# A change to a kernel

A Trainium2 kernel in raw Bass. Each change is traced through the code before it is run; then its result is given, and at the end why.

## The inputs

From the reference program:

~~~python
kernel_name = 'mk_vit_tower_cls_d4_tok_img256_r4_1f2343'
~~~

The reference program's inputs, by name, type and shape:

~~~text
x: float32 [2, 64, 128, 64]
cls_tok: float32 [1, 1, 64]
L0_tok_W: float32 [64, 1152]
L0_attn_Wqkv: float32 [64, 192]
L0_attn_Wproj: float32 [64, 64]
L0_attn_bproj: float32 [64]
L0_attn_ln_g: float32 [64]
L0_attn_ln_b: float32 [64]
L0_attn_Wg1: float32 [64, 16]
L0_attn_bg1: float32 [16]
L0_attn_Wg2: float32 [16, 64]
L0_attn_bg2: float32 [64]
L0_ffn_gate_w: float32 [64, 8]
L0_ffn_gate_b: float32 [8]
L0_ffn_w1: float32 [8, 64, 256]
L0_ffn_b1: float32 [8, 256]
L0_ffn_w2: float32 [8, 256, 64]
L0_ffn_b2: float32 [8, 64]
L1_attn_gamma: float32 [64]
L1_attn_beta: float32 [64]
L1_attn_Wq: float32 [64, 256]
L1_attn_Wk: float32 [64, 256]
L1_attn_Wv: float32 [64, 256]
L1_attn_Wg: float32 [64, 256]
L1_attn_bg: float32 [256]
L1_attn_Wo: float32 [256, 64]
L1_attn_bo: float32 [64]
L1_ffn_Wg: float32 [64, 8]
L1_ffn_bg: float32 [8]
L1_ffn_W1: float32 [8, 64, 128]
L1_ffn_b1: float32 [8, 128]
L1_ffn_W2: float32 [8, 128, 64]
L1_ffn_b2: float32 [8, 64]
L2_attn_dt: float32 [64, 16]
L2_attn_B_w: float32 [16, 64]
L2_attn_C_w: float32 [64, 16]
L2_attn_conv_w: float32 [64, 1, 4]
L2_attn_conv_b: float32 [64]
L2_attn_in_w: float32 [128, 64]
L2_attn_in_b: float32 [128]
L2_attn_out_w: float32 [64, 64]
L2_attn_out_b: float32 [64]
L2_attn_gamma: float32 [64]
L2_attn_beta: float32 [64]
L2_ffn_router_w1: float32 [64, 32]
L2_ffn_router_b1: float32 [32]
L2_ffn_router_w2: float32 [32, 6]
L2_ffn_router_b2: float32 [6]
L2_ffn_expert_w1: float32 [6, 64, 64]
L2_ffn_expert_b1: float32 [6, 64]
L2_ffn_expert_w2: float32 [6, 64, 64]
L2_ffn_expert_b2: float32 [6, 64]
L2_ffn_expert_w3: float32 [6, 64, 64]
L2_ffn_expert_b3: float32 [6, 64]
L3_attn_position_states: float32 [1, 2048, 64]
L3_attn_W_in: float32 [256, 64]
L3_attn_conv_w: float32 [128, 4]
L3_attn_conv_b: float32 [128]
L3_attn_W_x: float32 [48, 128]
L3_attn_W_dt: float32 [128, 16]
L3_attn_b_dt: float32 [128]
L3_attn_A_log: float32 [128, 16]
L3_attn_Dp: float32 [128]
L3_attn_W_out: float32 [64, 128]
L3_attn_W_lin: float32 [64, 64]
L3_attn_b_lin: float32 [64]
L3_attn_ln1_g: float32 [64]
L3_attn_ln1_b: float32 [64]
L3_attn_W_exp: float32 [128, 64]
L3_attn_b_exp: float32 [128]
L3_attn_W_sq: float32 [64, 128]
L3_attn_b_sq: float32 [64]
L3_attn_ln2_g: float32 [64]
L3_attn_ln2_b: float32 [64]
L3_ffn_Wg: float32 [64, 8]
L3_ffn_bg: float32 [8]
L3_ffn_bias: float32 [8]
L3_ffn_W1: float32 [8, 64, 128]
L3_ffn_b1: float32 [8, 128]
L3_ffn_W2: float32 [8, 128, 64]
L3_ffn_b2: float32 [8, 64]
~~~

## The kernel

This version passes the check below. Parts that the changes do not touch are left out, as marked.

~~~python
import concourse.bass as bass
from concourse import mybir
from contextlib import ExitStack
F32 = mybir.dt.float32
BF16 = mybir.dt.bfloat16
F32R = mybir.dt.float32r
ALU = mybir.AluOpType
ACT = mybir.ActivationFunctionType
AX = mybir.AxisListType
NB = 2
D = 64
P = NB * D
NTOK = 1025
NCH, CH = 3, 342
TP = NCH * CH
NT, TT = 9, 114
NV, NN = 64, 16
CAPACITY = 321
EPS = 1e-5
LAST = NTOK - (NCH - 1) * CH
# ... lines 21 to 27 stand in the diff
    [("a1_g", 1), ("a1_b", 1), ("a1_wq", 256), ("a1_wk", 256), ("a1_wv", 256), ("a1_wg", 512), ("a1_bg", 2),
     ("a1_wo", 128), ("a1_bo", 1), ("tdiff", 128), ("f1_gate", 16), ("f1_gbias", 16), ("f1_b2", 128)],
# ... lines 30 to 48 left out
class Steps:
    def __init__(self, sem):
        self.sem = sem
        self.n = 0
    def mark(self, instruction):
        self.n += 1
        instruction.then_inc(self.sem, 1)
        return self.n
    def settle(self, engine, instruction):
        engine.wait_ge(self.sem, self.mark(instruction))
class Chip:
    def __init__(self, nc, ctx):
        self.nc, self.ctx = nc, ctx
        def sb(name, shape, dt=F32):
            return ctx.enter_context(nc.sbuf_tensor(name, shape, dt))
# ... lines 64 to 77 stand in the diff
    def sem(self, name):
        return self.nc.alloc_semaphore(name)
# ... lines 80 to 92 left out
    def w(self, name, rows=128, first=0, cols=None, row0=0):
        at, n = COL[name]
        return self.small[row0:row0 + rows, at + first:at + first + (n - first if cols is None else cols)]
    def need(self, engine, group):
        engine.wait_ge(self.small_loaded[group], 16)
def chunk(t, c):
    return t[:, c * CH:(c + 1) * CH]
def chunks(t):
    return t.rearrange("p (c n) -> p c n", n=CH)
def norm_tensor(chip, k, src, ready=None):
    nc, pe = chip.nc, chip.nc.tensor
# ... lines 104 to 125 stand in the diff
        act_func_set_id=table_set, name=nc.get_next_instruction_name(), engine=mybir.EngineType.Activation))
def norm_scalar(chip, k, twice=False):
    nc, a = chip.nc, chip.nc.scalar
    eps = chip.w("eps", first=1 if twice else 0, cols=1)
# ... lines 130 to 136 stand in the diff
                             scale=1.0 + EPS if twice else 1.0).then_inc(chip.ln_log, 1)
        a.wait_ge(chip.ln_log, NCH * k + c + 1)
        nc.scalar.activation(chunk(chip.rs, c), chunk(chip.sq, c), ACT.Exp,
                             scale=-0.5).then_inc(chip.ln_rstd, 1)
def tokenise(chip, x, xedge, tokw, cls2, small):
    nc = chip.nc
    with ExitStack() as ctx:
        def sb(name, shape):
            return ctx.enter_context(nc.sbuf_tensor(name, shape, F32))
# ... lines 146 to 180 left out
        def _(pe):
            pe.wait_ge(s_w, 16)
            chip.need(pe, 0)
            dft = chip.w("dft", rows=18)
            for d in range(D):
                for half in range(2):
                    last = nc.tensor.matmul(pw[64 * half:64 * half + 64, 8 * d:8 * d + 8], tw[:, d, :],
                                            dft[:, 8 * half:8 * half + 8], start=True, stop=True)
            last.then_inc(s_wp, 1)
            pe.wait_ge(s_wl, 1)
            pe.wait_ge(s_e, 16)
            for r in range(4):
                last = nc.tensor.matmul(pe_edge, wl[:, r].rearrange("p t d -> p (t d)"),
                                        xe[:, :, :].rearrange("p b v -> p (b v)"), start=(r == 0), stop=(r == 3))
            last.then_inc(s_edge, 1)
            for b in range(NB):
                for j in range(2):
                    pe.wait_ge(s_x[b][j], 16)
                    for r in range(4):
                        last = nc.tensor.matmul(chip.psum[:, 2 * b + j, :], wl[:, r].rearrange("p t d -> p (t d)"),
                                                xt[:, b, 8 * j:8 * j + 8, r, :], start=(r == 0), stop=(r == 3))
                    last.then_inc(s_conv, 1)
        @block.vector
        def _(v):
            nc.vector.memset(chip.h[:, NTOK:TP], 0.0).then_inc(s_hi, 1)
            v.wait_ge(s_wp, 1)
            nc.vector.tensor_copy(wl[:, :, :, :], pw.rearrange("p (d t r) -> p r t d", t=2, r=4)).then_inc(s_wl, 1)
            for b in range(NB):
                hv = chip.h[64 * b:64 * b + 64, 1:NTOK].rearrange("p (v n) -> p n v", n=NN)
                v.wait_ge(s_lo, 2 * b + 2)
                for n0, n1, src in ((0, 7, chip.psum[64:128, 2 * b, NV:8 * NV]),
                                    (7, 15, chip.psum[64:128, 2 * b + 1, :])):
                    nc.vector.tensor_tensor(hv[:, n0:n1, :], src.rearrange("p (m v) -> p m v", v=NV),
                                            hv[:, n0:n1, :], ALU.add).then_inc(s_hi, 1)
# ... lines 215 to 218 left out
def linear_attention(chip):
    nc = chip.nc
    k_ln = chip.next_norm()
    with ExitStack() as ctx:
        def sb(name, shape):
            return ctx.enter_context(nc.sbuf_tensor(name, shape, F32))
        xn, ke, q, g = sb("xn", [P, TP]), sb("ke", [P, TP]), sb("q", [P, TP]), sb("g", [P, TP])
        vt, kt = sb("vt", [TT, NT, 128]), sb("kt", [TT, NT, 128])
        hg = sb("hg", [32, TP])
        kmax, nmax, ksum, kinv = sb("kmax", [P, NCH]), sb("nmax", [P, 1]), sb("ksum", [P, NCH]), sb("kinv", [P, 2])
        rs2, sq2 = sb("rs2", [P, TP]), sb("sq2", [P, TP])
        cx = sb("cx", [P, 128])
        (s_r2, s_k, s_xn, s_g1, s_hg, s_g2, s_v, s_vt, s_nmax, s_ke, s_q, s_qs, s_kt, s_kts, s_cx, s_cxs, s_o,
         s_og, s_p) = (chip.stage_sem("a0_" + n) for n in (
             "rstd2", "k", "xn", "gate1", "gate1_act", "gate2", "v", "v_sb", "neg_max", "kexp", "q", "q_sb",
             "kt", "kt_sb", "context", "context_sb", "out", "gated", "proj"))
        s_step = chip.stage_sem("a0_dve_step")
# ... lines 236 to 238 left out
        pa, pb, pc = chip.pa, chip.pb, chip.pc
        @block.tensor
        def _(pe):
            norm_tensor(chip, k_ln, chip.h)
            chip.need(pe, 1)
            for c in range(NCH):
                pe.wait_ge(chip.ln_out, NCH * k_ln + c + 1)
                nc.tensor.matmul(pa[:, c, 0:CH], chip.w("a0_wk"), chunk(chip.xl, c), start=True, stop=True).then_inc(s_k, 1)
            pe.wait_ge(s_r2, NCH)
            for j in range(NT):
                last = nc.tensor.matmul(pb[0:TT, j // 3, 128 * (j % 3):128 * (j % 3) + 128],
                                        chip.xl[:, TT * j:TT * j + TT], chip.w("a0_wv"), start=True, stop=True)
            last.then_inc(s_v, 1)
# ... lines 252 to 262 left out
            for j in range(NT):
                last = nc.tensor.transpose(pb[0:TT, j // 3, 128 * (j % 3):128 * (j % 3) + 128],
                                           ke[:, TT * j:TT * j + TT], chip.w("ident"))
            last.then_inc(s_kt, 1)
# ... lines 267 to 274 left out
            for j in range(NT):
                last = nc.tensor.matmul(pc[:, 0, 0:128], kt[:, j, :], vt[:, j, :], start=(j == 0), stop=(j == NT - 1))
            last.then_inc(s_cx, 1)
# ... lines 278 to 285 left out
        def _(act):
            norm_scalar(chip, k_ln)
            for c in range(NCH):
# ... lines 289 to 291 left out
                nc.scalar.activation(chunk(rs2, c), chunk(sq2, c), ACT.Exp, scale=-0.5).then_inc(s_r2, 1)
            act.wait_ge(s_nmax, 1)
            for c in range(NCH):
                n = LAST if c == NCH - 1 else CH
                nc.scalar.activation(ke[:, c * CH:c * CH + n], pa[:, c, 0:n], ACT.Exp, bias=nmax[:, :],
                                     accum_out=ksum[:, c:c + 1]).then_inc(s_ke, 1)
            for c in range(NCH):
                act.wait_ge(s_g1, c + 1)
                nc.scalar.activation(hg[:, c * CH:(c + 1) * CH], pc[0:32, c % 2, 0:CH], ACT.Gelu,
                                     bias=chip.w("a0_bg1", rows=32)).then_inc(s_hg, 1)
# ... lines 302 to 304 left out
            for c in range(NCH):
                act.wait_ge(s_g2, c + 1)
                nc.scalar.activation(chunk(g, c), pc[:, c % 2, 0:CH], ACT.Sigmoid,
                                     bias=chip.w("a0_bg2")).then_inc(s_gate, 1)
# ... lines 309 to 315 stand in the diff
                n = LAST if c == NCH - 1 else CH
                last = steps.mark(nc.vector.reduce_max(kmax[:, c:c + 1], pa[:, c, 0:n], AX.X))
            v.wait_ge(s_step, last)
# ... lines 319 to 325 stand in the diff
            v.wait_ge(s_v, 1)
            nc.vector.tensor_copy(vt[:, :, :].rearrange("p (c j) n -> p c j n", c=3), pb[0:TT, :, 0:384].rearrange("p c (j n) -> p c j n", n=128)
# ... lines 328 to 335 left out
            nc.vector.scalar_tensor_tensor(cx[:, :], pc[:, 0, 0:128], kinv[:, 1:2], chip.w("a0_mask"),
# ... lines 337 to 341 left out
            for c in range(NCH):
                v.wait_ge(s_p, c + 1)
                nc.vector.scalar_tensor_tensor(chunk(chip.h, c), pb[:, c, 0:CH], chip.w("a0_bproj"),
                                               chunk(chip.h, c), ALU.add, ALU.add).then_inc(s_step, 1)
def route_vector(chip, steps, r, kind, n_e, group_bias2, s):
# ... lines 347 to 370 left out
    def spread():
        nc.vector.tensor_tensor(r["d"][:, :, :], lg[:, :, :], over_experts(m1), ALU.subtract).then_inc(s["d"], 1)
# ... lines 373 to 432 left out
HS_RING = 3
LEAD = 2
BARRED_WORD = (40 + 127) << 7
def experts2(chip, name, slab, group, n_e, hc, func, kind):
    nc = chip.nc
    k_ln = chip.next_norm()
# ... lines 439 to 446 left out
    with ExitStack() as ctx:
        def sb(nm, shape, dt=F32):
            return ctx.enter_context(nc.sbuf_tensor(nm, shape, dt))
# ... lines 450 to 468 left out
        pa, pb, pc = chip.pa, chip.pb, chip.pc
# ... lines 470 to 486 left out
        def _(pe):
# ... lines 488 to 510 left out
            def first(i, n):
# ... lines 512 to 516 left out
                for b in range(NB):
                    out = hidden[m % 2][:, b, 0:CH]
                    for part in range(2):
                        last = nc.tensor.matmul(out, wsp[:, k, part, 128 * h:128 * h + 128], chunk(xsp[:, b], c),
                                                start=(part == 0), stop=(part == 1 and weighted))
                    if not weighted:
                        last = nc.tensor.matmul(out, sel(i, k, b), chunk(r["rows16"][0:sel_rows], c), start=False, stop=True)
                last.then_inc(s["first"], 1)
                if weighted:
                    pe.wait_ge(s["spread_sb"], 2 * nu * i + m + 1)
                    nc.tensor.matmul(gate_bank[m % 2][:, 0:CH], sel(i, k, 0), chunk(r["rows16"][0:sel_rows], c),
                                     start=True, stop=True).then_inc(s["spread"], 1)
            def second(i, n):
# ... lines 530 to 536 left out
                for b in range(NB):
                    last = nc.tensor.matmul(out[64 * b:64 * b + 64, 0:CH], second_w[:, k, 64 * h:64 * h + 64], hs[:, n % HS_RING, b, :],
                                            start=weighted, stop=weighted, skip_group_check=True)
                last.then_inc(s["second"], 1)
# ... lines 541 to 555 left out
        def _(act):
            norm_scalar(chip, k_ln)
            act.wait_ge(chip.ln_out, NCH * (k_ln + 1))
            for b in range(NB):
                half = slice(64 * b, 64 * b + 64)
                nc.scalar.activation(xsp[half, b], chip.xl[half, :], ACT.Copy).then_inc(s["high"], 1)
# ... lines 562 to 567 left out
            with act.Fori(0, pairs) as i:
                for n in range(2 * nu):
                    k, c, h = unit(n)
                    if weighted:
                        act.wait_ge(s["spread"], 2 * nu * i + n + 1)
# ... lines 573 to 579 left out
                    nc.scalar.activation(hs[:, n % HS_RING], hidden[n % 2][:, :, 0:CH], func,
                                         bias=col(k, h)).then_inc(s["act"], 1)
            if kind == "switch":
                for c in range(NCH):
                    act.wait_ge(s["prob"], c + 1)
                    nc.scalar.activation(chunk(probs, c), pb[:, c, 0:CH], ACT.Copy).then_inc(s["prob_sb"], 1)
# ... lines 586 to 592 stand in the diff
            for b in range(NB):
                own, other = slice(64 * b, 64 * b + 64), slice(64 - 64 * b, 128 - 64 * b)
                nc.vector.tensor_tensor(xsp[other, b], chip.xl[own, :], xsp[own, b].bitcast(F32),
                                        ALU.subtract).then_inc(s["low"], 1)
            v.wait_ge(s["rows"], 1)
            if kind == "switch":
# ... lines 599 to 603 left out
                steps.settle(v, nc.vector.tensor_scalar(thr[:, :], pc[0:e2, 0, 0:1], -1.0, float(CAPACITY), ALU.mult, ALU.add))
# ... lines 605 to 607 left out
                nc.vector.tensor_scalar(r["rows16"][0:e2, :], cnt[:, :], 1.0, None, ALU.subtract).then_inc(s["rows_sb"], 1)
            else:
# ... lines 610 to 613 left out
                else:
                    nc.vector.tensor_copy(chunks(r["rows"][0:k_rows]), pb[0:k_rows, :, 0:CH]).then_inc(s["rows_sb"], 1)
                    nc.vector.tensor_scalar(chunks(r["rows16"][0:k_rows]), pb[0:k_rows, :, 0:CH], 1.0, None,
                                            ALU.subtract).then_inc(s["rows_sb"], 1)
# ... lines 618 to 622 left out
            def split_weights(i, k):
# ... lines 624 to 626 left out
                nc.vector.tensor_tensor(wsp[:, k, 1], of_expert(i, k, 0, hid), wsp[:, k, 0].bitcast(F32),
                                        ALU.subtract).then_inc(s["wsplit"], 1)
# ... lines 629 to 672 left out
def row_attention(chip):
    nc = chip.nc
    k_ln = chip.next_norm()
# ... lines 676 to 678 left out
    with ExitStack() as ctx:
        def sb(name, shape):
            return ctx.enter_context(nc.sbuf_tensor(name, shape, F32))
# ... lines 682 to 684 left out
        prod = sb("a1prod", [P, NB, hc])
# ... lines 686 to 689 left out
        s_mn, s_t, s_ts, s_g, s_gs, s_a, s_red, s_d, s_att, s_wa, s_gp, s_gate, s_o, s_og, s_y, s_h, s_step = (
# ... lines 691 to 693 left out
        pa, pb, pc = chip.pa, chip.pb, chip.pc
        units = [(s, k, c) for s in range(NB) for k in range(2) for c in range(NCH)]
        @block.tensor
        def _(pe):
            norm_tensor(chip, k_ln, chip.h)
            chip.need(pe, 2)
            for j in range(NT):
                pe.wait_ge(s_mn, 4)
                last = nc.tensor.transpose(pa[0:TT, j // 3, 128 * (j % 3):128 * (j % 3) + 128],
                                           mn[:, TT * j:TT * j + TT], chip.w("ident"))
            last.then_inc(s_t, 1)
# ... lines 705 to 713 left out
            for j in range(NT):
                last = nc.tensor.matmul(pc[:, 0, 0:128], mt[:, j, :], mt[:, j, :], start=(j == 0), stop=(j == NT - 1))
            last.then_inc(s_g, 1)
# ... lines 717 to 736 left out
            for s in range(NB):
                for c in range(NCH):
                    for k in range(2):
                        pe.wait_ge(s_og, 6 * s + 3 * k + c + 1)
                        last = nc.tensor.matmul(pa[64 * s:64 * s + 64, c, 0:CH], chip.w("a1_wo", first=64 * k, cols=64),
                                                g[:, s, k, c * CH:(c + 1) * CH], start=(k == 0), stop=(k == 1))
                    last.then_inc(s_y, 1)
        @block.scalar
        def _(act):
            norm_scalar(chip, k_ln, twice=True)
            chip.need(act, 2)
            for u, (s, k, c) in enumerate(units):
                if u == 3:
                    act.wait_ge(s_g, 1)
                    nc.scalar.activation(gram[:, :], pc[:, 0, 0:128], ACT.Copy).then_inc(s_gs, 1)
                if u == 9:
                    act.wait_ge(s_d, 1)
                    nc.scalar.activation(att[:, :, :], pc[:, 1, 0:NB * n_heads].rearrange("p (s h) -> p s h", s=NB),
                                         ACT.Sigmoid, scale=scale).then_inc(s_att, 1)
                act.wait_ge(s_gp, u + 1)
                nc.scalar.activation(g[:, s, k, c * CH:(c + 1) * CH], pb[:, u % 3, 0:CH], ACT.Sigmoid,
                                     bias=chip.w("a1_bg", first=k, cols=1)).then_inc(s_gate, 1)
# ... lines 759 to 765 stand in the diff
                nc.vector.tensor_scalar(chunk(mn, c), chunk(chip.xl, c), chip.w("a1_g"), chip.w("a1_b"),
                                        ALU.mult, ALU.add).then_inc(s_mn, 1)
            v.wait_ge(s_mn, 3)
            nc.vector.memset(mn[:, NTOK:TP], 0.0).then_inc(s_mn, 1)
# ... lines 770 to 772 left out
            for s in range(NB):
                v.wait_ge(s_a, s + 1)
                steps.settle(v, nc.vector.tensor_tensor(prod[:, s, :], pa[:, s, 0:hc], chip.w("a1_wk"), ALU.mult))
            nc.vector.tensor_reduce(red[:, :, :], prod[:, :, :].rearrange("p s (h c) -> p s h c", c=c_head), AX.X,
                                    ALU.add).then_inc(s_red, 1)
            v.wait_ge(s_att, 1)
            for s in range(NB):
                last = nc.vector.tensor_tensor(wa[:, s, :].rearrange("p (h c) -> p h c", c=c_head),
                                               chip.w("a1_wv").rearrange("p (h c) -> p h c", c=c_head),
                                               att[:, s, :].unsqueeze(2).to_broadcast([P, n_heads, c_head]), ALU.mult)
            last.then_inc(s_wa, 1)
            for u, (s, k, c) in enumerate(units):
# ... lines 785 to 787 left out
                nc.vector.tensor_tensor(gs, pc[:, u % 2, 0:CH], gs, ALU.mult).then_inc(s_og, 1)
# ... lines 789 to 792 left out
def scan_attention(chip):
    nc = chip.nc
    k_ln = chip.next_norm()
    ns = 32
    with ExitStack() as ctx:
        def sb(name, shape):
            return ctx.enter_context(nc.sbuf_tensor(name, shape, F32))
# ... lines 800 to 804 left out
        acc, col = sb("a2acc", [P, 2 * NCH]), sb("a2col", [P, 6])
        s_xp, s_xps, s_res, s_ress, s_conv, s_da, s_das, s_db, s_y, s_y2, s_y2s, s_p, s_o, s_m, s_negm, s_sq, s_v, s_vl, s_rs, s_h, s_step = (
# ... lines 807 to 810 left out
        pa, pb, pc = chip.pa, chip.pb, chip.pc
        @block.tensor
        def _(pe):
            norm_tensor(chip, k_ln, chip.h)
            chip.need(pe, 3)
            for c in range(NCH):
                pe.wait_ge(chip.ln_out, NCH * k_ln + c + 1)
                nc.tensor.matmul(pa[:, c, 0:CH], chip.w("a2_wxp"), chunk(chip.xl, c), start=True, stop=True).then_inc(s_xp, 1)
            for c in range(NCH):
                nc.tensor.matmul(pb[:, c, 0:CH], chip.w("a2_wres"), chunk(chip.xl, c), start=True, stop=True).then_inc(s_res, 1)
# ... lines 821 to 836 left out
            nc.tensor.matmul(pc[:, 0, 0:NCH], chip.w("chmean"), acc[:, 0:NCH], start=True, stop=True).then_inc(s_m, 1)
            pe.wait_ge(s_sq, 1)
            nc.tensor.matmul(pc[:, 1, 0:1], chip.w("chmean"), col[:, 1:2], start=True, stop=True).then_inc(s_v, 1)
        @block.scalar
        def _(act):
            norm_scalar(chip, k_ln)
            for c in range(NCH):
                act.wait_ge(s_xp, c + 1)
                nc.scalar.activation(xp[:, 3 + c * CH:3 + (c + 1) * CH], pa[:, c, 0:CH], ACT.Identity,
                                     bias=chip.w("a2_bxp")).then_inc(s_xps, 1)
            for c in range(NCH):
                act.wait_ge(s_da, c + 1)
                nc.scalar.activation(da[:, c * CH:(c + 1) * CH], pa[0:ns, c, 0:CH], ACT.Exp).then_inc(s_das, 1)
            for c in range(NCH):
# ... lines 851 to 857 stand in the diff
            act.wait_ge(s_vl, 1)
            nc.scalar.activation(col[:, 3:4], col[:, 2:3], ACT.Exp, scale=-0.5).then_inc(s_rs, 1)
        @block.vector
        def _(v):
# ... lines 862 to 868 stand in the diff
                a = c * CH
# ... lines 870 to 898 left out
            nc.vector.tensor_reduce(col[:, 0:1], pc[:, 0, 0:NCH], AX.X, ALU.add, negate=True).then_inc(s_negm, 1)
# ... lines 900 to 903 left out
            nc.vector.tensor_tensor(chip.h[:, 0:NTOK], chip.h[:, 0:NTOK], o[:, 0:NTOK], ALU.add).then_inc(s_h, 1)
def experts3(chip, slab):
    nc = chip.nc
    k_ln = chip.next_norm()
# ... lines 908 to 910 left out
    with ExitStack() as ctx:
        def sb(nm, shape, dt=F32):
            return ctx.enter_context(nc.sbuf_tensor(nm, shape, dt))
# ... lines 914 to 922 left out
        pa, pb, pc = chip.pa, chip.pb, chip.pc
# ... lines 924 to 933 left out
        def _(pe):
            norm_tensor(chip, k_ln, chip.h)
            chip.need(pe, 3)
            for c in range(NCH):
                pe.wait_ge(chip.ln_out, NCH * k_ln + c + 1)
                nc.tensor.matmul(pa[0:64, c, 0:CH], chip.w("f2_rw1"), chunk(chip.xl, c), start=True, stop=True).then_inc(s["router"], 1)
            pe.wait_ge(s["router_sb"], NCH)
            for j in range(NT):
                last = nc.tensor.matmul(pc[0:TT, 1, e2 * j:e2 * j + e2], rh[:, TT * j:TT * j + TT],
                                        chip.w("f2_gate", rows=64), start=True, stop=True)
            last.then_inc(s["logits"], 1)
            pe.wait_ge(s["gates"], 1)
            for j in range(NT):
                last = nc.tensor.transpose(pb[0:k_rows, j // 3, TT * (j % 3):TT * (j % 3) + TT], r["tg"][:, j, :],
                                           chip.w("ident", rows=TT, cols=TT))
            last.then_inc(s["rows"], 1)
# ... lines 950 to 970 left out
            def pair(i, last_pair):
                for n in range(2 * nu):
# ... lines 973 to 978 left out
                    nc.tensor.matmul(pa[:, c, 0:CH], ws[:, k, 256:384], hg[:, n % ring, :], start=False, stop=False,
                                     skip_group_check=True).then_inc(s["third"], 1)
# ... lines 981 to 988 left out
        def _(act):
            norm_scalar(chip, k_ln)
            for c in range(NCH):
                act.wait_ge(s["router"], c + 1)
                nc.scalar.activation(rh[:, c * CH:(c + 1) * CH], pa[0:64, c, 0:CH], ACT.Relu,
                                     bias=chip.w("f2_rb1", rows=64)).then_inc(s["router_sb"], 1)
            route_scalar(chip, r, "probs", s)
            act.sem_inc(s["act"], ring)
            with act.Fori(0, pairs) as i:
                for n in range(2 * nu):
# ... lines 999 to 1001 left out
                    nc.scalar.activation(h1[:, n % ring, :], pc[:, n % ring, 0:CH], ACT.Relu,
                                         bias=ws[:, k, 384:385]).then_inc(s["act"], 1)
# ... lines 1004 to 1010 stand in the diff
            nc.vector.tensor_copy(chunks(r["rows"][:, :]), pb[0:k_rows, :, 0:CH]).then_inc(s["rows_sb"], 1)
# ... lines 1012 to 1026 left out
def mamba(chip, selbc):
    nc = chip.nc
    k_ln, k_ln1, k_ln2 = chip.next_norm(), chip.next_norm(), chip.next_norm()
    n_s = 16
    with ExitStack() as ctx:
        def sb(name, shape, dt=F32):
            return ctx.enter_context(nc.sbuf_tensor(name, shape, dt))
        sel = sb("a3sel", [128, n_s * 2 * 128], BF16)
        xs = sb("a3xs", [128, NB, 3 + TP])
        xc, z, dt, u = (sb("a3" + n, [128, NB, TP]) for n in ("xc", "z", "dt", "u"))
# ... lines 1037 to 1040 left out
        bcp = sb("a3bcp", [128, NB, TP], BF16)
        an, ddp = sb("a3an", [128, n_s]), sb("a3ddp", [128, 128])
        da, hst, cs, pr = (sb("a3" + n, [128, 2, TP]) for n in ("da", "hst", "cs", "pr"))
        dbx = sb("a3dbx", [128, 2, TP])
        m1 = sb("a3m1", [P, TP])
        r1, n1 = sb("a3r1", [P, TP]), sb("a3n1", [P, TP])
        names = ("sel_loaded", "xs", "xs_sb", "z", "z_sb", "conv", "xc", "dbl", "dbl_sb", "dt", "abs", "exp", "log",
                 "dt_pos", "dt_done", "parts", "aexp", "a", "dp", "u", "b_spread", "c_spread", "da", "dbx", "scan",
                 "c_sb", "prod", "summed", "start", "yo", "wout", "wout_sb", "wlin", "r1", "n1", "up", "up_sb",
                 "down", "r2", "n2", "h", "step")
        s = {x: chip.stage_sem("a3_" + x) for x in names}
        block = ctx.enter_context(nc.Block())
# ... lines 1053 to 1058 stand in the diff
        @block.tensor
        def _(pe):
            norm_tensor(chip, k_ln, chip.h)
            chip.need(pe, 4)
            pe.wait_ge(chip.ln_out, NCH * (k_ln + 1))
            for b, c in bc:
                nc.tensor.matmul(bank[b][:, c, 0:CH], chip.w("a3_win", first=128 * b, cols=128), chunk(chip.xl, c),
                                 start=True, stop=True).then_inc(s["xs"], 1)
            for n, (b, c) in enumerate(bc):
                pe.wait_ge(s["xs_sb"], n + 1)
                nc.tensor.matmul(bank[b][:, c, 0:CH], chip.w("a3_win", first=256 + 128 * b, cols=128),
                                 chunk(chip.xl, c), start=True, stop=True).then_inc(s["z"], 1)
            for n, (b, c) in enumerate(bc):
                pe.wait_ge(s["z_sb"], n + 1)
                pe.wait_ge(s["xc"], b + 1)
                nc.tensor.matmul(bank[b][0:48, c, 0:CH], chip.w("a3_wx"), chunk(xc[:, b], c), start=True,
                                 stop=True).then_inc(s["dbl"], 1)
            for n, (b, c) in enumerate(bc):
# ... lines 1077 to 1079 left out
            pe.wait_ge(s["sel_loaded"], 16)
            pe.wait_ge(s["parts"], 2)
# ... lines 1082 to 1107 stand in the diff
                    nc.tensor.matmul(pa[:, c, 0:CH], ddp[:, :], chunk(xc[:, b], c), start=True, stop=False,
# ... lines 1109 to 1118 stand in the diff
                                 start=True, stop=True).then_inc(s["wout"], 1)
            for c in range(NCH):
# ... lines 1121 to 1132 stand in the diff
        @block.scalar
        def _(act):
            norm_scalar(chip, k_ln)
            chip.need(act, 4)
            nc.scalar.activation(an[:, :], chip.w("a3_alog"), ACT.Exp).then_inc(s["aexp"], 1)
            for n, (b, c) in enumerate(bc):
# ... lines 1139 to 1141 left out
            for n, (b, c) in enumerate(bc):
                act.wait_ge(s["z"], n + 1)
                nc.scalar.activation(chunk(z[:, b], c), bank[b][:, c, 0:CH], ACT.Silu).then_inc(s["z_sb"], 1)
            for b in range(NB):
                act.wait_ge(s["conv"], b + 1)
                nc.scalar.activation(xc[:, b], xc[:, b], ACT.Silu).then_inc(s["xc"], 1)
            for n, (b, c) in enumerate(bc):
                act.wait_ge(s["dbl"], n + 1)
                nc.scalar.activation(chunk(dbl[:, b], c), bank[b][0:48, c, 0:CH], ACT.Copy).then_inc(s["dbl_sb"], 1)
            for b in range(NB):
                act.wait_ge(s["dt"], NCH * (b + 1))
                nc.scalar.activation(chunks(t1[:, b]), bank[b][:, :, 0:CH], ACT.Abs, bias=chip.w("a3_bdt")).then_inc(s["abs"], 1)
# ... lines 1154 to 1157 left out
            for b in range(NB):
                act.wait_ge(s["exp"], b + 1)
                nc.scalar.activation(da[:, b], t1[:, b], ACT.Ln, bias=chip.w("eps", first=2, cols=1)).then_inc(s["log"], 1)
            act.wait_ge(s["a"], 1)
            act.wait_ge(s["dt_done"], NB)
            act.sem_inc(s["c_sb"], 2)
            for b in range(NB):
                with act.Fori(0, n_s // 2) as i:
                    for k in range(2):
                        g = n_s * b + k
                        act.wait_ge(s["scan"], 2 * i + g + 1)
                        nc.scalar.activation(da[:, k], dt[:, b], ACT.Exp, scale=an[:, bass.ds(2 * i + k, 1)]
                                             ).then_inc(s["da"], 1)
                        act.wait_ge(s["prod"], 2 * i + g + 1)
                        for c in range(NCH):
                            act.wait_ge(s["c_spread"], 6 * i + 3 * g + c + 1)
                            nc.scalar.activation(chunk(cs[:, k], c), pc[:, (3 * k + c) % 2, 0:CH], ACT.Copy
                                                 ).then_inc(s["c_sb"], 1)
            for c in range(NCH):
# ... lines 1177 to 1183 stand in the diff
            norm_scalar(chip, k_ln2)
        @block.gpsimd
        def _(pool):
            pool.sem_inc(s["prod"], 2)
            for b in range(NB):
                with pool.Fori(0, n_s // 2) as i:
                    for k in range(2):
                        g = n_s * b + k
                        pool.wait_ge(s["scan"], 2 * i + g + 1 + 2)
                        pool.wait_ge(s["c_sb"], 6 * i + 3 * g + 3 + 2)
                        pool.wait_ge(s["summed"], 2 * i + g + 1)
                        nc.gpsimd.tensor_tensor(pr[:, k], hst[:, k], cs[:, k], ALU.mult).then_inc(s["prod"], 1)
        @block.vector
        def _(v):
# ... lines 1198 to 1204 stand in the diff
            nc.vector.tensor_scalar(an[:, :], an[:, :], -1.0, None, ALU.mult).then_inc(s["a"], 1)
            for b in range(NB):
                v.wait_ge(s["xs_sb"], NCH * (b + 1))
                steps.settle(v, nc.vector.tensor_scalar(xc[:, b], xs[:, b, 0:TP], chip.w("a3_convw", cols=1),
                                                        chip.w("a3_convb"), ALU.mult, ALU.add))
                for k in range(1, 4):
                    i = nc.vector.scalar_tensor_tensor(xc[:, b], xs[:, b, k:k + TP], chip.w("a3_convw", first=k, cols=1),
                                                       xc[:, b], ALU.mult, ALU.add)
# ... lines 1213 to 1217 left out
            steps.settle(v, nc.vector.tensor_copy(bcp[0:32], dbl[0:32]))
            steps.settle(v, nc.vector.tensor_tensor(rem[:, :, :], dbl[0:32], bcp[0:32], ALU.subtract))
# ... lines 1220 to 1222 left out
            nc.vector.tensor_copy(bcp[64:96], rem[:, :, :]).then_inc(s["parts"], 1)
# ... lines 1224 to 1242 left out
            v.sem_inc(s["summed"], 2)
            v.sem_inc(s["dbx"], 1)
            for b in range(NB):
                with v.Fori(0, n_s // 2) as i:
                    for k in range(2):
                        g = n_s * b + k
# ... lines 1249 to 1254 left out
                        v.wait_ge(s["prod"], 2 * i + g + 1)
                        nc.vector.tensor_tensor_scan(hst[:, k], da[:, k], dbx[:, k], 0.0, ALU.mult, ALU.add
                                                     ).then_inc(s["scan"], 1)
                v.wait_ge(s["summed"], n_s * (b + 1) + 2)
                nc.vector.tensor_tensor(chunks(u[:, b]), pa[:, :, 0:CH], chunks(z[:, b]), ALU.mult).then_inc(s["yo"], 1)
            for c in range(NCH):
# ... lines 1261 to 1281 stand in the diff
        work = [
            lambda: tokenise(chip, t["x"], t["xedge"], t["tokw"], t["cls2"], t["small"]),
# ... lines 1284 to 1295 left out
        s_out = chip.sem("out_written")
        with nc.Block() as block:
            @block.sync
            def _(sp):
                sp.dma_start(out, chip.h[:, 0:NTOK]).then_inc(s_out, 16)
                sp.wait_ge(s_out, 16)
def pack(i):
# ... lines 1303 to 1305 left out
    def put(name, a, row0=0):
        at, n = COL[name]
        a = np.asarray(a)
        if a.ndim == 1:
            a = a[:, None]
        assert a.shape[1] == n, (name, a.shape)
        small[row0:row0 + a.shape[0], at:at + n] = a
    def bd(w):
        w = np.asarray(w)
        z = np.zeros((2 * w.shape[0], 2 * w.shape[1]), f)
        z[:w.shape[0], :w.shape[1]] = w
        z[w.shape[0]:, w.shape[1]:] = w
        return z
    def two(v):
        return np.concatenate([np.asarray(v), np.asarray(v)])
    def one_seq(w):
        w = np.asarray(w)
        return bd(w)
# ... lines 1324 to 1326 left out
    ang = 2 * np.pi * k * p / 16
    dft = np.concatenate([np.cos(ang), -np.sin(ang)], 0) / 4
# ... lines 1329 to 1334 stand in the diff
    put("a0_wq", bd(wqkv[:, 0:64]))
    put("a0_wk", bd(wqkv[:, 64:128]))
    put("a0_wv", bd(wqkv[:, 128:192]))
    put("a0_wproj", bd(i["L0_attn_Wproj"]))
    put("a0_wg1", bd(i["L0_attn_Wg1"]))
    put("a0_wg2", bd(i["L0_attn_Wg2"]))
    put("a0_mask", np.kron(np.eye(16), np.ones((8, 8))).astype(f))
# ... lines 1342 to 1348 left out
    def parts(b2, n):
        return np.concatenate([bd(b2)] * n, 0)
# ... lines 1351 to 1353 left out
    sel = np.zeros((2, 128), f)
# ... lines 1355 to 1499 left out
~~~

## The check

Each version is built for the chip and then run in the instruction-level simulator with its race detector on. The run must end, and the outputs must be finite and agree with the reference within bounds. A version can fail by a data race, a semaphore race, a deadlock, NaN or inf, wrong values, a read of memory that it has not written, or a refusal by the build. The simulator fills memory that was never written with NaN and refuses most reads of bytes that still belong to an earlier tile.

## Change 1, to the kernel above

~~~diff
--- before.py
+++ after.py
@@ -21,7 +21,7 @@
 SERIES_BELOW = 2.0 ** -6
 FLT_MAX = 3.4028234663852886e38
 GROUPS = [
-    [("dft", 16), ("mean", 128), ("eps", 3), ("ident", 128)],
+    [("dft", 16), ("mean", 128), ("centre", 128), ("eps", 3), ("ident", 128)],
     [("a0_wk", 128), ("a0_wq", 128), ("a0_wv", 128), ("a0_wproj", 128), ("a0_wg1", 32), ("a0_wg2", 128),
      ("a0_mask", 128), ("a0_g", 1), ("a0_b", 1), ("a0_bproj", 1), ("a0_bg1", 1), ("a0_bg2", 1),
      ("f0_gate", 16), ("f0_gbias", 16), ("f0_b2", 128), ("seqsel", 128), ("rev8", 16), ("rev6", 12), ("shift", 16)],
@@ -64,14 +64,12 @@
         self.small = sb("small", [128, NSMALL])
         self.h = sb("h", [P, TP])
         self.xl = sb("xl", [P, TP])
-        self.xc = sb("xc", [P, TP])
         self.sq = sb("sq", [P, TP])
         self.rs = sb("rs", [P, TP])
         self.psum = ctx.enter_context(nc.psum_tensor("psum", [128, 8, 512], F32))
         self.pa, self.pb, self.pc = self.psum[:, 0:3], self.psum[:, 3:6], self.psum[:, 6:8]
         self.small_loaded = [self.sem(f"small_loaded{g}") for g in range(len(GROUPS))]
-        self.ln_mean, self.ln_centred = self.sem("ln_mean"), self.sem("ln_centred")
-        self.ln_square, self.ln_var = self.sem("ln_square"), self.sem("ln_var")
+        self.ln_centred, self.ln_square, self.ln_var = self.sem("ln_centred"), self.sem("ln_square"), self.sem("ln_var")
         self.ln_log, self.ln_rstd, self.ln_out = self.sem("ln_log"), self.sem("ln_rstd"), self.sem("ln_out")
         self.norms = 0
         self.stage_sems, self.cleared = [], []
@@ -104,22 +102,20 @@
     for c in range(NCH):
         if ready is not None:
             pe.wait_ge(ready, c + 1)
-        nc.tensor.matmul(chip.pa[:, c, 0:CH], chip.w("mean"), chunk(src, c),
-                         start=True, stop=True).then_inc(chip.ln_mean, 1)
+        nc.tensor.matmul(chip.pa[:, c, 0:CH], chip.w("centre"), chunk(src, c),
+                         start=True, stop=True).then_inc(chip.ln_centred, 1)
     for c in range(NCH):
         pe.wait_ge(chip.ln_square, NCH * k + c + 1)
         nc.tensor.matmul(chip.pb[:, c, 0:CH], chip.w("mean"), chunk(chip.sq, c),
                          start=True, stop=True).then_inc(chip.ln_var, 1)
-def norm_vector(chip, k, src, out):
+def norm_vector(chip, k, out, then=None):
     nc, v = chip.nc, chip.nc.vector
     for c in range(NCH):
-        v.wait_ge(chip.ln_mean, NCH * k + c + 1)
-        nc.vector.tensor_tensor(chunk(chip.xc, c), chunk(src, c), chip.pa[:, c, 0:CH],
-                                ALU.subtract).then_inc(chip.ln_centred, 1)
-    for c in range(NCH):
         v.wait_ge(chip.ln_rstd, NCH * k + c + 1)
-        nc.vector.tensor_tensor(chunk(out, c), chunk(chip.xc, c), chunk(chip.rs, c),
+        nc.vector.tensor_tensor(chunk(out, c), chip.pa[:, c, 0:CH], chunk(chip.rs, c),
                                 ALU.mult).then_inc(chip.ln_out, 1)
+        if then is not None:
+            then(c)
 EXP_LN, GELU = 6, 10
 def load_functions(nc, table_set):
     nc.scalar.add_instruction(mybir.InstLoadActFuncSet(
@@ -130,7 +126,7 @@
     load_functions(nc, EXP_LN)
     for c in range(NCH):
         a.wait_ge(chip.ln_centred, NCH * k + c + 1)
-        nc.scalar.activation(chunk(chip.sq, c), chunk(chip.xc, c), ACT.Square).then_inc(chip.ln_square, 1)
+        nc.scalar.activation(chunk(chip.sq, c), chip.pa[:, c, 0:CH], ACT.Square).then_inc(chip.ln_square, 1)
     for c in range(NCH):
         a.wait_ge(chip.ln_var, NCH * k + c + 1)
         nc.scalar.activation(chunk(chip.sq, c), chip.pb[:, c, 0:CH], ACT.Ln, bias=eps,
@@ -309,7 +305,7 @@
         @block.vector
         def _(v):
             steps = Steps(s_step)
-            norm_vector(chip, k_ln, chip.h, chip.xl)
+            norm_vector(chip, k_ln, chip.xl)
             chip.need(v, 1)
             for c in range(NCH):
                 v.wait_ge(s_k, c + 1)
@@ -319,7 +315,7 @@
             nc.vector.tensor_reduce(nmax[:, :], kmax[:, :], AX.X, ALU.max, negate=True).then_inc(s_nmax, 1)
             for c in range(NCH):
                 v.wait_ge(s_r2, c + 1)
-                steps.settle(v, nc.vector.tensor_tensor(chunk(xn, c), chunk(chip.xc, c), chunk(rs2, c), ALU.mult))
+                steps.settle(v, nc.vector.tensor_tensor(chunk(xn, c), chip.pa[:, c, 0:CH], chunk(rs2, c), ALU.mult))
                 nc.vector.tensor_scalar(chunk(xn, c), chunk(xn, c), chip.w("a0_g"), chip.w("a0_b"),
                                         ALU.mult, ALU.add).then_inc(s_xn, 1)
             nc.vector.memset(ke[:, NTOK:TP], 0.0).then_inc(s_ke, 1)
@@ -586,7 +582,7 @@
         @block.vector
         def _(v):
             steps = Steps(s["step"])
-            norm_vector(chip, k_ln, chip.h, chip.xl)
+            norm_vector(chip, k_ln, chip.xl)
             chip.need(v, group)
             assert route_vector(chip, steps, r, kind, n_e, name == "f3", s) == n_gates
             v.wait_ge(s["high"], NB)
@@ -759,7 +755,7 @@
         @block.vector
         def _(v):
             steps = Steps(s_step)
-            norm_vector(chip, k_ln, chip.h, chip.xl)
+            norm_vector(chip, k_ln, chip.xl)
             chip.need(v, 2)
             for c in range(NCH):
                 v.wait_ge(chip.ln_out, NCH * k_ln + c + 1)
@@ -851,7 +847,7 @@
                 act.wait_ge(s_res, c + 1)
                 nc.scalar.activation(chunk(res, c), pb[:, c, 0:CH], ACT.Silu, bias=chip.w("a2_bres")).then_inc(s_ress, 1)
             act.wait_ge(s_negm, 1)
-            nc.scalar.activation(chip.xc[:, 0:NTOK], o[:, 0:NTOK], ACT.Square, bias=col[:, 0:1],
+            nc.scalar.activation(chip.sq[:, 0:NTOK], o[:, 0:NTOK], ACT.Square, bias=col[:, 0:1],
                                  accum_out=col[:, 1:2]).then_inc(s_sq, 1)
             act.wait_ge(s_v, 1)
             nc.scalar.activation(col[:, 2:3], pc[:, 1, 0:1], ACT.Ln, bias=chip.w("eps", cols=1)).then_inc(s_vl, 1)
@@ -862,7 +858,7 @@
             steps = Steps(s_step)
             nc.vector.memset(xp[:, 0:3], 0.0).then_inc(s_xps, 1)
             steps.settle(v, nc.vector.memset(zero[:, :], 0.0))
-            norm_vector(chip, k_ln, chip.h, chip.xl)
+            norm_vector(chip, k_ln, chip.xl)
             chip.need(v, 3)
             for c in range(NCH):
                 v.wait_ge(s_xps, c + 2)
@@ -1004,7 +1000,7 @@
         @block.vector
         def _(v):
             steps = Steps(s["step"])
-            norm_vector(chip, k_ln, chip.h, chip.xl)
+            norm_vector(chip, k_ln, chip.xl)
             chip.need(v, 3)
             route_vector(chip, steps, r, "probs", n_e, False, s)
             v.wait_ge(s["rows"], 1)
@@ -1053,6 +1049,7 @@
         pa, pb, pc = chip.pa, chip.pb, chip.pc
         bank = [pa, pb]
         bc = [(b, c) for b in range(NB) for c in range(NCH)]
+        cb = [(c, b) for c in range(NCH) for b in range(NB)]
         @block.sync
         def _(sp):
             sp.dma_start(sel[:, :], selbc.bitcast(BF16)).then_inc(s["sel_loaded"], 16)
@@ -1082,26 +1079,30 @@
             pe.wait_ge(s["dp"], 1)
             pe.wait_ge(s["dt_pos"], NB)
             pe.wait_ge(s["abs"], NB)
-            def spread(b, i, k):
+            def spread_b(b, i, k):
                 g = n_s * b + k
                 pe.wait_ge(s["dbx"], 2 * i + g + 1)
                 for c in range(NCH):
                     last = nc.tensor.matmul(pb[:, c, 0:CH], sel[:, bass.ds(i * 512 + 256 * k, 128)],
                                             chunk(bcp[:, b], c), start=True, stop=True)
                 last.then_inc(s["b_spread"], 1)
-                for c in range(NCH):
-                    pe.wait_ge(s["c_sb"], 6 * i + 3 * g + c + 1)
-                    nc.tensor.matmul(pc[:, (3 * k + c) % 2, 0:CH], sel[:, bass.ds(i * 512 + 256 * k + 128, 128)],
-                                     chunk(bcp[:, b], c), start=True, stop=True).then_inc(s["c_spread"], 1)
-            def add_up(b, i, k):
-                pe.wait_ge(s["prod"], 2 * i + n_s * b + k + 1 + 2)
-                for c in range(NCH):
-                    last = nc.tensor.matmul(pa[:, c, 0:CH], chip.w("ident"), chunk(pr[:, k], c), start=False,
-                                            stop=False, skip_group_check=True)
-                last.then_inc(s["summed"], 1)
-            for b in range(NB):
-                spread(b, 0, 0)
-                spread(b, 0, 1)
+            def spread_c(b, i, k, c):
+                g = n_s * b + k
+                pe.wait_ge(s["c_sb"], 6 * i + 3 * g + c + 1)
+                nc.tensor.matmul(pc[:, (3 * k + c) % 2, 0:CH], sel[:, bass.ds(i * 512 + 256 * k + 128, 128)],
+                                 chunk(bcp[:, b], c), start=True, stop=True).then_inc(s["c_spread"], 1)
+            def add_up(b, i, k, c):
+                if c == 0:
+                    pe.wait_ge(s["prod"], 2 * i + n_s * b + k + 1 + 2)
+                last = nc.tensor.matmul(pa[:, c, 0:CH], chip.w("ident"), chunk(pr[:, k], c), start=False,
+                                        stop=False, skip_group_check=True)
+                if c == NCH - 1:
+                    last.then_inc(s["summed"], 1)
+            for b in range(NB):
+                for k in range(2):
+                    spread_b(b, 0, k)
+                    for c in range(NCH):
+                        spread_c(b, 0, k, c)
                 if b:
                     pe.wait_ge(s["yo"], b)
                 for c in range(NCH):
@@ -1109,10 +1110,16 @@
                                      skip_group_check=True)
                 with pe.Fori(0, n_s // 2 - 1) as i:
                     for k in range(2):
-                        spread(b, i + 1, k)
-                        add_up(b, i, k)
+                        spread_b(b, i + 1, k)
+                        spread_c(b, i + 1, k, 0)
+                        spread_c(b, i + 1, k, 1)
+                        add_up(b, i, k, 0)
+                        spread_c(b, i + 1, k, 2)
+                        add_up(b, i, k, 1)
+                        add_up(b, i, k, 2)
                 for k in range(2):
-                    add_up(b, n_s // 2 - 1, k)
+                    for c in range(NCH):
+                        add_up(b, n_s // 2 - 1, k, c)
             for b, c in bc:
                 pe.wait_ge(s["yo"], b + 1)
                 nc.tensor.matmul(pb[64 * b:64 * b + 64, c, 0:CH], chip.w("a3_wout"), chunk(u[:, b], c),
@@ -1121,12 +1128,12 @@
                 pe.wait_ge(s["wout_sb"], c + 1)
                 nc.tensor.matmul(pa[:, c, 0:CH], chip.w("a3_wlin"), chunk(m1, c), start=True, stop=True).then_inc(s["wlin"], 1)
             norm_tensor(chip, k_ln1, r1, s["r1"])
-            for b, c in bc:
-                pe.wait_ge(s["n1"], NCH)
+            for c, b in cb:
+                pe.wait_ge(s["n1"], c + 1)
                 nc.tensor.matmul(bank[b][:, c, 0:CH], chip.w("a3_wexp", first=128 * b, cols=128), chunk(n1, c),
                                  start=True, stop=True).then_inc(s["up"], 1)
-            for b, c in bc:
-                pe.wait_ge(s["up_sb"], 2 * NCH)
+            for c, b in cb:
+                pe.wait_ge(s["up_sb"], 2 * (c + 1))
                 nc.tensor.matmul(pa[64 * b:64 * b + 64, c, 0:CH], chip.w("a3_wsq"), chunk(t1[:, b], c),
                                  start=True, stop=True).then_inc(s["down"], 1)
             norm_tensor(chip, k_ln2, r1, s["r2"])
@@ -1177,7 +1184,7 @@
                 act.wait_ge(s["wout"], NCH + c + 1)
                 nc.scalar.activation(chunk(m1, c), pb[:, c, 0:CH], ACT.Copy).then_inc(s["wout_sb"], 1)
             norm_scalar(chip, k_ln1)
-            for n, (b, c) in enumerate(bc):
+            for n, (c, b) in enumerate(cb):
                 act.wait_ge(s["up"], n + 1)
                 nc.scalar.activation(chunk(t1[:, b], c), bank[b][:, c, 0:CH], ACT.Relu, bias=chip.w("a3_bexp")
                                      ).then_inc(s["up_sb"], 1)
@@ -1198,7 +1205,7 @@
             steps = Steps(s["step"])
             steps.settle(v, nc.vector.memset(xs[:, :, 0:3], 0.0))
             nc.vector.memset(bcp[96:128], 0.0).then_inc(s["parts"], 1)
-            norm_vector(chip, k_ln, chip.h, chip.xl)
+            norm_vector(chip, k_ln, chip.xl)
             chip.need(v, 4)
             nc.vector.tensor_scalar(ddp[:, :], chip.w("ident"), chip.w("a3_dp"), None, ALU.mult).then_inc(s["dp"], 1)
             v.wait_ge(s["aexp"], 1)
@@ -1261,21 +1268,21 @@
                 v.wait_ge(s["wlin"], c + 1)
                 nc.vector.scalar_tensor_tensor(chunk(r1, c), pa[:, c, 0:CH], chip.w("a3_blin"), chunk(chip.xl, c),
                                                ALU.add, ALU.add).then_inc(s["r1"], 1)
-            norm_vector(chip, k_ln1, r1, n1)
-            for c in range(NCH):
+            def affine1(c):
                 v.wait_ge(chip.ln_out, NCH * k_ln1 + c + 1)
                 nc.vector.tensor_scalar(chunk(n1, c), chunk(n1, c), chip.w("a3_g1"), chip.w("a3_b1"), ALU.mult, ALU.add
                                         ).then_inc(s["n1"], 1)
-            for c in range(NCH):
-                v.wait_ge(s["down"], NCH + c + 1)
+            norm_vector(chip, k_ln1, n1, affine1)
+            for c in range(NCH):
+                v.wait_ge(s["down"], 2 * (c + 1))
                 nc.vector.scalar_tensor_tensor(chunk(r1, c), pa[:, c, 0:CH], chip.w("a3_bsq"), chunk(n1, c),
                                                ALU.add, ALU.add).then_inc(s["r2"], 1)
-            norm_vector(chip, k_ln2, r1, n1)
-            for c in range(NCH):
+            def affine2(c):
                 v.wait_ge(chip.ln_out, NCH * k_ln2 + c + 1)
                 steps.settle(v, nc.vector.tensor_scalar(chunk(n1, c), chunk(n1, c), chip.w("a3_g2"), chip.w("a3_b2"),
                                                         ALU.mult, ALU.add))
                 nc.vector.tensor_tensor(chunk(chip.h, c), chunk(chip.h, c), chunk(n1, c), ALU.add).then_inc(s["h"], 1)
+            norm_vector(chip, k_ln2, n1, affine2)
 def build(nc, t, out, stages=9):
     with ExitStack() as ctx:
         chip = Chip(nc, ctx)
@@ -1329,6 +1336,7 @@
     dft = dft.reshape(18, 2, 2, 4).transpose(0, 2, 1, 3).reshape(18, 16)
     put("dft", dft.astype(f))
     put("mean", bd(np.full((64, 64), 1 / 64, f)))
+    put("centre", bd(np.eye(64, dtype=f) - f(1 / 64)))
     put("eps", np.tile(np.array([[EPS, EPS * EPS, 1.0]], f), (128, 1)))
     put("ident", np.eye(128, dtype=f))
     wqkv = i["L0_attn_Wqkv"]
~~~

### Trace

1. The diff in order.
- `GROUPS[0]` gains `("centre", 128)`.
- `Chip` drops `xc` [P, 1026] and `ln_mean`.
- `norm_tensor` multiplies by `centre` into `pa[:, c, 0:CH]` and increments `ln_centred`.
- `norm_vector` loses `src` and its subtract loop, reads `pa` times `rs`, and gains `then`.
- `norm_scalar` squares from `pa`.
- Linear attention: new `norm_vector` call; `xn` is built from `chip.pa` and `rs2`.
- experts2, row_attention, scan_attention, experts3: call signature; scan's Square dumps into `sq`.
- mamba: adds `cb`, splits `spread` into `spread_b`/`spread_c`, makes `add_up` per chunk, reorders up and down matmuls and Relu, and turns the affines into callbacks.
- `pack` fills `centre`.

2. `centre`. `bd(np.eye(64) - 1/64)` has shape 128x128, matching its declared 128 columns. It is symmetric, so `lhsT.T @ src` is src minus the mean of its 64 rows. `norm_tensor` already used `mean` from the same group, so the group load covers `centre` too. SBUF: 512 bytes added per partition, 4104 removed. Closed.

3. Norm semaphores. For norm k, chunk c, the matmul brings `ln_centred` to 3k+c+1 and Square waits for exactly that value. Square increments `ln_square`, then come the variance matmul in `pb`, Ln, Exp and `ln_rstd` 3k+c+1. The vector multiply waits there, so its read of `pa[:, c]` follows PE's write and ACT's read by that chain. It takes one PSUM input (`pa`) and one SBUF input (`rs`), which VectorE may do. Each removed subtract wait has a replacement in this chain.

4. Who may overwrite `pa[:, c]` before the new multiply reads it? In linear attention, scan and experts3, PE waits `ln_out` 3*k_ln+c+1 before writing bank c. For c=0, 1, 2 that increment is attached to the multiply that read the same bank. Mamba waits for all three. No overwrite precedes this first read at those places; the opening of the experts2 router is in left-out lines.

5. Linear attention reads the centred tensor a second time: `tensor_tensor(chunk(xn, c), chip.pa[:, c, 0:CH], chunk(rs2, c), ALU.mult)`. Is the centred value still in `pa` then?
PE order: centring into pa banks 0, 1, 2; variances into pb; then `matmul(pa[:, c, 0:CH], chip.w("a0_wk"), chunk(chip.xl, c), start=True, stop=True)` with `s_k`.
Vector order: three `norm_vector` multiplies; three `reduce_max` on `pa[:, c, 0:n]` after `s_k` c+1; the settled maximum; `nmax`; only then the `xn` loop.
- c=0: `reduce_max` has waited `s_k` >= 1, so bank 0 holds K.
- c=1: `s_k` >= 2 is already passed, so bank 1 holds K.
- c=2: `s_k` >= 3 is passed, so bank 2 holds K.
All three overwrites have completed before the first `xn` multiply on every schedule. `xn` becomes K times `rs2`, then the affine with `a0_g` and `a0_b`. Before, it was `xc` times `rs2`, from an SBUF buffer the K matmul never touched. K is finite and written, so neither NaN nor an unwritten read arises.

6. Does anything restore the centred tensor? The printed PE lines between K and the `xn` reads are the wait for `s_r2` and the V matmuls into `pb`. The left-out PE lines come after V; a recomputation there would also destroy K, which ACT still needs for `ke`. The vector lines of this stretch are printed and recompute nothing. The gate path fed by `s_xn` therefore starts from wrong numbers.

7. Same banks, ACT beside vector. After `s_nmax`, ACT runs `activation(ke..., pa[:, c, 0:n], ACT.Exp...)`. Vector, needing only `s_r2`, reads `pa[:, c]` for `xn`. ACT issued all `s_r2` work before waiting for `s_nmax`, so both may read bank 0 at once with nothing between them. The Trainium skill's PSUM page says a ScalarE read against a VectorE read of one bank and quadrant collides on the chip. Both are reads, so no byte depends on their order; whether the detector reports a read pair is not fixed by the code. In mamba PE waits separately for `dt_pos` and `abs`, which hints at two readers of one bank there, though the lines between are left out. This remains a possible earlier report.

8. Mamba loop. Let unit n = 2i+k with b=0. `spread_c(n+2, 0)` waits `c_sb` 3n+7, which with the initial 2 means 3n+5 copies; unit n+1 supplies up to 3n+6 and ACT there needs products only through n-1. `spread_c(n+2, 1)` needs 3n+6 copies. `add_up(n, 0)` waits `prod` n+3, product n, whose pool wait needs sums through n-2, already issued. `spread_c(n+2, 2)` needs 3n+7 copies, the first of unit n+2, for which ACT wants product n. First trip n=0, middle n=6 and last pipelined n=13 follow the same counts; units 14 and 15 drain after the loop. `summed` rises once per unit, at c=2. No cycle appears.

9. Mamba tail. For c, `up` order (c,0),(c,1) matches Relu's `enumerate(cb)`: counts 1..6. `up_sb` 2(c+1) means both Relus of chunk c have read `pa[:, c]` and `pb[:, c]`, so `down` may overwrite pa bank c. The vector's `down` wait 2(c+1) covers both halves. `n1` c+1 follows the multiply's read of `pa[:, c]`, and Ln has finished with `pb[:, c]` by then. The second norm's centring waits `r2` c+1, attached to the reader of that bank. `affine1` and `affine2` each wait `ln_out` for their own chunk. Counts agree.

10. Scan's Square now writes `sq`, which the norm finished reading before `ln_rstd`, upstream of `xl` and all that follows; the variance matmul's read also precedes that point. Closed.

11. Weighing: the clobbered centred tensor of step 5 occurs on every schedule and yields finite but wrong `xn`. The unordered read pair in step 7 is the rival if the detector counts it. The forecast is a completed run whose output disagrees with the reference, with a bank conflict report as second choice.

Verdict before the run: it gives wrong values (chance of passing: 3 in 100).

### Result

The version failed with a data race.

~~~text
PsumBankConflict: PSUM bank conflict (core 0): Activation READ(psum) and the earlier DVE READ(psum) both use PSUM bank 0, partitions 0-31, and nothing orders them: the earlier instruction is DVE instruction #16 and engine Activation is only synchronized with DVE instructions through #15.
Prior Instruction I-421 : DVE TensorTensor wait:S[a0_rstd2]>=1 out=[dt.float32@xn_set:[[1026, 128], [1, 342]]] in=[dt.float32@psum_set:[[4096, 128], [1, 342]], dt.float32@rs2_set:[[1026, 128], [1, 342]]] op=AluOpType.mult  update:S[a0_dve_step]++1
Current Instruction I-386 : ACT Activation wait:S[a0_neg_max]>=1 out=[dt.float32@ke_set:[[1026, 128], [1, 342]], dt.float32@ksum_set:[[3, 128], [1, 1]]] in=[dt.float32@psum_set:[[4096, 128], [1, 342]], dt.float32@nmax_set:[[1, 128], [1, 1]], 1, 0] func=ActivationFunctionType.Exp  update:S[a0_kexp]++1
~~~

## Trying a fix

Step 7 found this conflict: I-421 is the `xn` multiply and I-386 the `ke` Exp, both on bank 0. DVE #16 lies beyond #15, the `nmax` reduce. Step 5's overwrite has the same root, so the repair must finish the centred reads before K is written.

~~~diff
--- before.py
+++ after.py
@@ -240,4 +240,5 @@
             for c in range(NCH):
                 pe.wait_ge(chip.ln_out, NCH * k_ln + c + 1)
+                pe.wait_ge(s_xn, c + 1)
                 nc.tensor.matmul(pa[:, c, 0:CH], chip.w("a0_wk"), chunk(chip.xl, c), start=True, stop=True).then_inc(s_k, 1)
             pe.wait_ge(s_r2, NCH)
@@ -309,4 +310,9 @@
             chip.need(v, 1)
             for c in range(NCH):
+                v.wait_ge(s_r2, c + 1)
+                steps.settle(v, nc.vector.tensor_tensor(chunk(xn, c), chip.pa[:, c, 0:CH], chunk(rs2, c), ALU.mult))
+                nc.vector.tensor_scalar(chunk(xn, c), chunk(xn, c), chip.w("a0_g"), chip.w("a0_b"),
+                                        ALU.mult, ALU.add).then_inc(s_xn, 1)
+            for c in range(NCH):
                 v.wait_ge(s_k, c + 1)
                 n = LAST if c == NCH - 1 else CH
@@ -314,9 +320,4 @@
             v.wait_ge(s_step, last)
             nc.vector.tensor_reduce(nmax[:, :], kmax[:, :], AX.X, ALU.max, negate=True).then_inc(s_nmax, 1)
-            for c in range(NCH):
-                v.wait_ge(s_r2, c + 1)
-                steps.settle(v, nc.vector.tensor_tensor(chunk(xn, c), chip.pa[:, c, 0:CH], chunk(rs2, c), ALU.mult))
-                nc.vector.tensor_scalar(chunk(xn, c), chunk(xn, c), chip.w("a0_g"), chip.w("a0_b"),
-                                        ALU.mult, ALU.add).then_inc(s_xn, 1)
             nc.vector.memset(ke[:, NTOK:TP], 0.0).then_inc(s_ke, 1)
             v.wait_ge(s_v, 1)
~~~

K chunk c now waits for `s_xn` c+1, which follows the multiply that read bank c, so `xn` gets centred values. The Exp waits for `s_nmax`, after every vector read of the centred values and of K in `pa`. `s_step` targets are recounted by `Steps`. A deadlock would need left-out lines 289 to 291 to depend on K; they likely read only `pb`. The remaining risk is a fault in experts2 or mamba that the first report hid. Chance of passing: 80 in 100.

The patched version passed the check.

The passing run confirms that the read pair is ordered and no left-out line closes a wait cycle; the guess that lines 289 to 291 read only `pb` is not itself shown. The patched version was not run on a chip. The patch cures both faults, as `xn` is built before K. It gives up the overlap of `xn` with the `ke` Exp, and each K matmul now waits for the affine too, though that reads no PSUM. No printed line shows another place to mend.

## Why change 1 failed

The deciding rule is that two engines may not access one PSUM bank and quadrant without order, read against read included. The message applies it and the Trainium skill's PSUM page states it. Before the change the `xn` multiply read `chip.xc`, in SBUF, so it touched no bank at all.

A chip would meet the fault too: the page reports an error status and wrong data for reads that overlap in time, and the clobbered values are wrong even without a collision (not run).

The trace in hindsight. Step 7 found the exact pair, then discounted it: "Both are reads, so no byte depends on their order; whether the detector reports a read pair is not fixed by the code." The page it cites says that ScalarE-read with VectorE-read collides and that colliding readers mostly get wrong data, so the first clause holds when one read ends before the other starts, but it leaves out the case in which they overlap, where bytes do change. The check also runs with a race detector, which was enough to treat a stated collision as a fault. "Possible" was too weak as well: neither `s_r2` nor `s_nmax` orders the two reads in either direction, so the missing order does not depend on timing.

Step 11 then ranked a wrong output first. Output comparison needs a finished run, while the detector stops at the unordered access. Steps 5 and 6 are right that `pa` held K and that `xn` would be wrong; the failing run did not reach that comparison. The semaphore counts in steps 3, 8 and 9 hold.

To carry over. When a change turns an SBUF operand into a PSUM read, list every other engine's access to that bank in the same quadrants, reads included, and check that each pair is ordered, by one wait or by a chain of them. Rank such an unordered pair above wrong values, since the detector meets it before outputs are compared.
